# A change to a kernel

A Trainium2 kernel in raw Bass. Each change is traced through the code before it is run; then its result is given, and at the end why.

## The inputs

From the reference program:

~~~python
kernel_name = 'mk_seq_preln_d1_jaxref_r8_221f88'
~~~

The reference program's inputs, by name, type and shape:

~~~text
L0_attn_x: float32 [4, 1024, 128]
L0_attn_dn_g: float32 [128]
L0_attn_dn_b: float32 [128]
L0_attn_gates_w: float32 [128, 384]
L0_attn_gates_b: float32 [384]
L0_attn_lr_w: float32 [128, 1]
L0_attn_lr_b: float32 [1]
L0_attn_out_w: float32 [128, 128]
L0_attn_out_b: float32 [128]
L0_attn_mn_g: float32 [128]
L0_attn_mn_b: float32 [128]
L0_attn_w1: float32 [128, 128]
L0_attn_b1: float32 [128]
L0_attn_w2: float32 [128, 128]
L0_attn_b2: float32 [128]
L0_ffn_gate_w: float32 [8, 128]
L0_ffn_expert_w: float32 [8, 128, 128]
~~~

## The kernel

This version passes the check below. Parts that the changes do not touch are left out, as marked.

~~~python
from contextlib import ExitStack
import concourse.bass as bass
from concourse import mybir
P = 128
Q = 32
EPS = 1e-5
ALU = mybir.AluOpType
ACT = mybir.ActivationFunctionType
AX_X = mybir.AxisListType.X
AX_XY = mybir.AxisListType.XY
F32 = mybir.dt.float32
I32 = mybir.dt.int32
def delta_block_kernel(
    nc: bass.Bass,
    x: bass.AP, dn_g: bass.AP, dn_b: bass.AP, gates_w: bass.AP, gates_b: bass.AP,
    lr_w: bass.AP, lr_b: bass.AP, out_w: bass.AP, out_b: bass.AP,
    mn_g: bass.AP, mn_b: bass.AP, w1: bass.AP, b1: bass.AP, w2: bass.AP, b2: bass.AP,
    gate_w: bass.AP, expert_w: bass.AP,
    out: bass.AP,
):
    NS, L, C = x.shape
    E, F, _ = expert_w.shape
    T = L // P
    NB = P // Q
    TN = T * NS
    NG = 2
    TG = T // NG
    GN = TG * NS
    VW = C + 1
    EH = E // 2
    KW = Q // 2
    assert C == P and F == P and NS == 4 and TN == Q and E == 8 and GN == KW
    PARTS = ((0, 1), (1, 2), (2, 3), (3, 4), (4, 6), (6, 8))
    PART = [j for j, (lo, hi) in enumerate(PARTS) for _ in range(lo, hi)]
    ALL, LOW, HIGH = (0, 1, 2, 3), (0, 1), (2, 3)
    XH_POOL = [()] + [LOW] * (TG - 1) + [(0, 1, 2)] * TG
    XH_ACT = [LOW] + [(2,)] * (TG - 1) + [()] * TG
    XH_DVE = [HIGH] + [(3,)] * (T - 1)
    x_v = x.rearrange("n (t p) c -> p t n c", p=P)
    out_v = out.rearrange("n (t p) c -> p t n c", p=P)
    with ExitStack() as ctx:
        def sb(name, shape, dtype=F32):
            return ctx.enter_context(nc.sbuf_tensor(name, shape, dtype))
        def sem(name):
            return ctx.enter_context(nc.semaphore(name))
        ps = ctx.enter_context(nc.psum_tensor("ps", [P, 8, 512], F32))
        def tiles(bank):
            return ps[:, bank, :].rearrange("p (n c) -> p n c", n=NS)
        def rows(t):
            return t.rearrange("p n c -> p (n c)")
# ... lines 51 to 67 left out
        COLS = (slice(0, 2 * F), slice(2 * F, 5 * F + E), slice(5 * F + E, 8 * F + E))
# ... lines 69 to 131 left out
        ya_ready, za_ready, y64_ready = sem("ya_ready"), sem("za_ready"), sem("y64_ready")
        yb_ready, zb_ready, t12_ready = [[sem(f"{name}_ready{g}") for g in range(2)] for name in ("yb", "zb", "t12")]
        ks_mm, rv_ready, w_mm, w_ready, lrw_ready = (sem("ks_mm"), sem("rv_ready"), sem("w_mm"), sem("w_ready"),
                                                     sem("lrw_ready"))
        s_mm, s_ready, m_mm = sem("s_mm"), sem("s_ready"), sem("m_mm")
# ... lines 137 to 139 left out
        dl_mm, h2_ready, xb_ready = sem("dl_mm"), sem("h2_ready"), sem("xb_ready")
        hst_done, hmv_done, hsd_done, hrr_done, hnb_done = (sem("hst_done"), sem("hmv_done"), sem("hsd_done"),
                                                            sem("hrr_done"), sem("hnb_done"))
        tn_ready, tT_mm, tT_ready = sem("tn_ready"), sem("tT_mm"), sem("tT_ready")
        hid_mm, hid_ready, out_mm, x1_ready = sem("hid_mm"), sem("hid_ready"), sem("out_mm"), sem("x1_ready")
# ... lines 145 to 149 left out
        def parts(j):
            m, w = Q - 1 - j, j // 2 + 1
            top = m if m * w < Q else (m + 1) // 2
            return [(half, lo, hi) for half, lo, hi in ((0, j + 1, j + 1 + top), (1, j + 1 + top, Q)) if hi > lo]
        ELIM = 4 + sum(2 * len(parts(j)) for j in range(Q - 1))
        PREP_BANK = (4, 4, 4, 4, 4, 5)
        def expert(e):
            if e < 2:
                return ps[:, 3, :].rearrange("p (n c) -> p n c", n=2)[:, :, e * F:e * F + F]
            if e < 5:
                return ps[:, 4:6, E + (e - 2) * F:E + (e - 1) * F]
            return ps[:, 6:8, (e - 5) * F:(e - 4) * F]
        block = ctx.enter_context(nc.Block())
        def earlier(eng, semaphore, value):
            if value > 0:
                eng.wait_ge(semaphore, value)
        def joined(eng, pair, t):
            if t > TG:
                eng.wait_ge(pair[1], t - TG)
            elif t > 0:
                eng.wait_ge(pair[0], t)
        def diagonal(t):
            return t[:, :, :].rearrange("p a b -> p (a b)")[:, 0:Q * Q:Q + 1]
        def span(of):
            return slice(of[0], of[-1] + 1)
        def upto(t, of):
            return NS * t + of[-1] + 1
        def by_block(t, g, r, b, lo=0, hi=TG):
            return t[r, TG * g + lo:TG * g + hi, :, Q * b:Q * b + Q].rearrange("p t n c -> p (t n) c")
        def both(n):
            return ps[:, 4 + n // 2, 2 * C * (n % 2):2 * C * (n % 2) + 2 * C]
        @block.sync
        def _(sp):
# ... lines 183 to 196 left out
            for t in range(T):
                if t == TG - 1:
                    continue
                sp.wait_ge(g_ready, t + 1)
                for b in LOW if t == TG - 2 else range(NB):
                    r = slice(Q * b, Q * b + Q)
                    sp.dma_start(gd[t // TG][r, t % TG * NS:t % TG * NS + NS, :],
                                 gg_all[r, t, :, Q * b:Q * b + Q]).then_inc(gd_sent[t // TG], 16)
            sp.wait_ge(tt_clear, 2)
            for g in range(NG):
                sp.wait_ge(dT_done, g + 1)
                def turned(b):
                    r = slice(Q * b, Q * b + Q)
                    return by_block(tt_all, g, r, b, 1), dT_all[g][r, NS:GN]
                def plain(b):
                    r = slice(Q * b, Q * b + Q)
                    return by_block(da_all, g, r, b, 1), d_all[g][r, NS:GN]
                for (dst, src), sent in ((turned(1), odd_sent), (turned(3), odd_sent), (plain(0), even_sent),
                                         (turned(2), even_sent), (plain(1), rest_sent), (turned(0), rest_sent)):
                    sp.dma_start(dst, src).then_inc(sent[g], 16)
            for t in range(T - 1):
                sp.wait_ge(added, t + 1)
                sp.dma_start(out_v[:, t], x_all[:, t]).then_inc(stored, 16)
            for half, ready, value in ((0, added, T), (1, last_added, 1)):
                sp.wait_ge(ready, value)
                n = slice(2 * half, 2 * half + 2)
                sp.dma_start(out_v[:, T - 1, n], x_all[:, T - 1, n]).then_inc(stored, 16)
            sp.wait_ge(stored, 16 * (T + 1))
        @block.gpsimd
        def _(pool):
            nc.gpsimd.memset(ident[:], 0.0).then_inc(zeroed, 1)
            nc.gpsimd.memset(cent[:], 1.0 / C).then_inc(zeroed, 1)
            nc.gpsimd.memset(onec[:], 1.0)
            nc.gpsimd.memset(epsc[:], EPS).then_inc(consts_ready, 1)
            pool.wait_ge(zeroed, 1)
            nc.gpsimd.affine_select(out=ident[:], in_=ident[:], compare_op=ALU.not_equal, fill=1.0, base=0,
                                    pattern=[[-1, P]], channel_multiplier=1).then_inc(ident_ready, 1)
            pool.wait_ge(ident_ready, 1)
            pool.wait_ge(zeroed, 2)
            nc.gpsimd.tensor_tensor(cent[:], ident[:], cent[:], ALU.subtract).then_inc(cent_ready, 1)
            for g in range(NG):
                nc.gpsimd.memset(xi[g][:], 0.0).then_inc(xi_ready, 1)
            nc.gpsimd.memset(da_all[0:Q, :, :, Q:2 * Q].rearrange("p t n c -> p (t n) c"), 0.0).then_inc(da_clear, 1)
            for t in range(5, T):
                last = nc.gpsimd.memset(tt_all[:, t], 0.0)
            last.then_inc(tt_clear, 1)
            for t in range(1, T):
                pool.wait_ge(rr_done, PART[t] + 1)
                for n in XH_POOL[t]:
                    nc.gpsimd.tensor_scalar(xh[:, t, n], x_all[:, t, n], mv[:, 0, t, n, 0:1], rr[:, t, 1, n:n + 1],
                                            ALU.subtract, ALU.mult).then_inc(xh_pool, 1)
            pool.wait_ge(g_loaded, 16 * 2)
            pool.wait_ge(v_loaded, 16 * 5)
            nc.gpsimd.tensor_scalar(bmean[:], dnb.broadcast_to([P, P]), 1.0 / C, None, ALU.mult).then_inc(scaled_w, 1)
            for of in (slice(0, C), slice(2 * C, 3 * C + 1)):
                nc.gpsimd.tensor_scalar(gall[:, of], wall[:, of], dng, None, ALU.mult).then_inc(scaled_w, 1)
            pool.wait_ge(tt_dve, NG)
            pool.wait_ge(w_loaded, 16 * 8)
            nc.gpsimd.tensor_scalar(bob[:], bob[:], 1.0 / C, None, ALU.mult).then_inc(bo_ready, 1)
            pool.wait_ge(xT_mm, T)
            for t in range(T):
                for n in LOW:
                    last = nc.gpsimd.tensor_scalar(h_all[:, t, n], x_all[:, t, n], mv[:, 0, t, n, 0:1], rr[:, t, 0, n:n + 1],
                                                   ALU.subtract, ALU.mult)
                last.then_inc(h_pool, 1)
            def xb2_(t):
                pool.wait_ge(h_pool, t + 1)
                pool.wait_ge(h_dve, t + 1)
                nc.gpsimd.tensor_tensor(x_all[:, t], x_all[:, t], b2s[:, :].unsqueeze(1).broadcast_to([P, NS, C]),
                                        ALU.add).then_inc(xb2_ready, 1)
            def xb_(t, of=ALL):
                pool.wait_ge(h2_ready, upto(t, of))
                pool.wait_ge(xb2_ready, t + 1)
                nc.gpsimd.tensor_tensor(x_all[:, t, span(of)], x_all[:, t, span(of)], h_all[:, t, span(of)],
                                        ALU.add).then_inc(xb_ready, len(of))
            def add_(t):
                pool.wait_ge(scaled, t + 1)
                n = span(LOW if t == T - 1 else ALL)
                nc.gpsimd.tensor_tensor(x_all[:, t, n], x_all[:, t, n], sel[t % 2][:, n], ALU.add).then_inc(added, 1)
            for t in range(TG):
                xb2_(t)
            xb_(0, LOW)
            xb_(0, HIGH)
            xb_(1)
            for t in range(T):
                if TG <= t + 2 < T:
                    xb2_(t + 2)
                if t + 2 < T:
                    xb_(t + 2)
                if t > 0:
                    add_(t - 1)
            add_(T - 1)
        @block.scalar
        def _(act):
            act.dma_start(wall[:, C:2 * C], gates_w[:, C:2 * C]).then_inc(k_loaded, 16)
            for dst, src in ((dng, dn_g.unsqueeze(1)), (dnb, dn_b.unsqueeze(1))):
                act.dma_start(dst, src).then_inc(g_loaded, 16)
            act.dma_start(bkc, gates_b[C:2 * C].unsqueeze(1)).then_inc(k_loaded, 16)
            def root(j):
                lo, hi = PARTS[j]
                act.wait_ge(ab_done, j + 1)
                nc.scalar.activation(sd[:, lo:hi], ab[:, lo:hi], ACT.Sqrt).then_inc(sd_done, 1)
            def xh_(t):
                act.wait_ge(nb_done, PART[t] + 1)
                for n in XH_ACT[t]:
                    nc.scalar.activation(xh[:, t, n], x_all[:, t, n], ACT.Identity, bias=nb[:, t, 1, n:n + 1],
                                         scale=rr[:, t, 1, n:n + 1]).then_inc(xh_act, 1)
            def xnT_(t):
                act.wait_ge(xT_mm, t + 1)
                nc.scalar.activation(rows(xnT_all[:, t]), ps[:, 0, :], ACT.Identity, bias=onec[:, 0:1]).then_inc(xnT_ready, 1)
            def kT_(t):
                act.wait_ge(kT_mm, t + 1)
                nc.scalar.activation(rows(kT_all[:, t]), ps[:, 1, :], ACT.Identity, bias=kb).then_inc(kT_ready, 1)
            def k_(t):
                act.wait_ge(k_mm, t + 1)
                nc.scalar.copy(rows(k_all[:, t]), ps[:, 4 + t // TG, :]).then_inc(k_ready, 1)
            def gg_(t):
                act.wait_ge(g_mm, t + 1)
                if t in (TG - 2, TG - 1):
                    for b in (3,) if t == TG - 2 else (2, 3):
                        r = slice(Q * b, Q * b + Q)
                        last = nc.scalar.copy(gd[0][r, t * NS:t * NS + NS, :], tiles(2 + t % 2)[r, :, Q * b:Q * b + Q])
                    last.then_inc(gd_act, 1)
                if t == TG - 1:
                    act.wait_ge(gd_copied, 1)
                nc.scalar.copy(rows(gg_all[:, t]), ps[:, 2 + t % 2, :]).then_inc(g_ready, 1)
            def v_(t):
                b = 4 if t == T - 1 else 2 * (t % 2)
                act.wait_ge(v_mm, t + 1)
                nc.scalar.copy(v_all[:, t].rearrange("p (b n) c -> p b (n c)", b=2), ps[:, b:b + 2, 0:2 * VW]).then_inc(v_ready, 1)
            def nkl_(g):
                act.wait_ge(lt_done, g + 1)
                nc.scalar.activation(nkl[g][:], diagonal(lt), ACT.Sqrt).then_inc(nkl_done, 1)
            root(0)
            xh_(0)
            act.wait_ge(g_loaded, 16 * 2)
            act.wait_ge(k_loaded, 16 * 2)
            nc.scalar.mul(gall[:, C:2 * C], wall[:, C:2 * C], dng).then_inc(scaled_k, 1)
            root(1)
            act.wait_ge(consts_ready, 1)
            xnT_(0)
            xh_(1)
            root(2)
            act.wait_ge(kb_ready, 1)
            for t in range(T):
                if t == TG - 2:
                    root(4)
                kT_(t)
                if t == TG - 1:
                    root(5)
                if t + 1 < T:
                    xnT_(t + 1)
                if t == 0:
                    root(3)
                if t + 2 < TG:
                    xh_(t + 2)
                if t >= TG:
                    k_(t - TG)
                gg_(t)
                if t == TG:
                    nkl_(0)
            def prep(j):
# ... lines 359 to 366 left out
                elif j == 4:
                    nc.scalar.copy(ewC[:, 0:2 * F], ps[:, PREP_BANK[j], 0:2 * F])
                    last = nc.scalar.copy(ewC[:, 2 * F + E:4 * F + E], ps[:, PREP_BANK[j], 2 * F:4 * F])
                else:
                    last = nc.scalar.copy(ewC[:, 4 * F + E:8 * F + E], ps[:, PREP_BANK[j], :])
                last.then_inc(prep_ready, 1)
            def plain_place(g):
                act.wait_ge(d_done, g + 1)
                nc.scalar.copy(by_block(da_all, g, slice(0, Q), 0, 0, 1), d_all[g][0:Q, 0:NS]).then_inc(tt_act, 1)
            def turned_place(g, b):
                act.wait_ge(dT_done, g + 1)
                act.wait_ge(tt_clear, 2)
                r = slice(Q * b, Q * b + Q)
                nc.scalar.copy(by_block(tt_all, g, r, b, 0, 1), dT_all[g][r, 0:NS]).then_inc(tt_act, 1)
            def ya(t):
                act.wait_ge(ya_mm, t + 1)
                nc.scalar.copy(yT[t % 2][0:Q].rearrange("p n c -> p (n c)"), ps[0:Q, 6, 0:NS * Q]).then_inc(ya_ready, 1)
            def yb(t):
                act.wait_ge(yb_mm, t + 1)
                nc.scalar.copy(yT[t % 2][2 * Q:3 * Q].rearrange("p n c -> p (n c)"),
                               ps[2 * Q:3 * Q, 7, 0:NS * Q]).then_inc(yb_ready[0], 1)
            def za(t):
                act.wait_ge(za_mm, t + 1)
                nc.scalar.mul(tt_all[0:Q, t, :, Q:2 * Q], ps[0:Q, 6, NS * Q:2 * NS * Q].rearrange("p (n c) -> p n c", n=NS), -1.0)
                nc.scalar.mul(da_all[Q:2 * Q, t, :, 0:Q],
                              ps[Q:2 * Q, 6, 2 * NS * Q:3 * NS * Q].rearrange("p (n c) -> p n c", n=NS), -1.0).then_inc(za_ready, 1)
            def zb(t):
                act.wait_ge(zb_mm, t + 1)
                nc.scalar.mul(tt_all[2 * Q:3 * Q, t, :, 3 * Q:4 * Q],
                              ps[2 * Q:3 * Q, 7, NS * Q:2 * NS * Q].rearrange("p (n c) -> p n c", n=NS),
                              -1.0).then_inc(zb_ready[0], 1)
            def y64_(t):
                act.wait_ge(y64_mm, t + 1)
                nc.scalar.copy(rows(y64[t % 2][:, :, :]), ps[0:2 * Q, 7, 0:2 * NS * Q]).then_inc(y64_ready, 1)
            def t12(t):
                act.wait_ge(t12_mm, t + 1)
                nc.scalar.mul(tt_all[0:2 * Q, t, :, 2 * Q:4 * Q],
                              ps[0:2 * Q, 7, 2 * NS * Q:4 * NS * Q].rearrange("p (n c) -> p n c", n=NS),
                              -1.0).then_inc(t12_ready[0], 1)
            def rv0(n):
                act.wait_ge(nk_done, 1)
                act.wait_ge(v_ready, 1)
                nc.scalar.mul(rv[:, n], v_all[:, 0, n, 0:C], nk[0][:, n:n + 1]).then_inc(rv_ready, 1)
            act.wait_ge(wv_mm, 1)
            nc.scalar.copy(wvc[:], ps[:, 6, 0:VW]).then_inc(wv_ready, 1)
            v_(0)
            prep(0)
            v_(1)
            prep(1)
            k_(4)
            for n in range(NS):
                rv0(n)
            v_(2)
            prep(2)
            k_(5)
            v_(3)
            prep(3)
            k_(6)
            v_(4)
            k_(7)
            plain_place(0)
            ya(0)
            yb(0)
            v_(5)
            turned_place(0, 2)
            zb(0)
            za(0)
            turned_place(0, 0)
            v_(6)
            y64_(0)
            ya(1)
            yb(1)
            t12(0)
            zb(1)
            v_(7)
            def w_(t, n):
                act.wait_ge(w_mm, t * NS + n + 1)
                nc.scalar.copy(ww[t % 2][:, n, 0:C], ps[:, n, C:2 * C]).then_inc(w_ready, 1)
            def lrw(t, n):
                act.wait_ge(w_ready, t * NS + n + 1)
                nc.scalar.mul(ww[t % 2][:, n, C:2 * C], ww[t % 2][:, n, 0:C], v_all[:, t, n, C:VW]).then_inc(lrw_ready, 1)
            def s_(t, pair):
                act.wait_ge(s_mm, 2 * t + pair + 1)
                nc.scalar.copy(sm[:, 2 * pair:2 * pair + 2],
                               ps[:, 4 + pair, :].rearrange("p (n c) -> p n c", n=2)[:, :, 0:C]).then_inc(s_ready, 1)
            for n in range(NS):
                w_(0, n)
            za(1)
            y64_(1)
            s_(0, 0)
            s_(0, 1)
            t12(1)
            for n in range(NS):
                lrw(0, n)
            ya(2)
            yb(2)
            nkl_(1)
            for t in range(1, TG - 1):
                w_(t, 0)
                w_(t, 1)
                lrw(t, 0)
                w_(t, 2)
                lrw(t, 1)
                w_(t, 3)
                lrw(t, 2)
                zb(t + 1)
                lrw(t, 3)
                za(t + 1)
                s_(t, 0)
                y64_(t + 1)
                s_(t, 1)
                t12(t + 1)
                if t + 2 < TG:
                    ya(t + 2)
                    yb(t + 2)
            plain_place(1)
            turned_place(1, 2)
            turned_place(1, 0)
            for t in range(TG - 1, T - 1):
                if t >= TG:
                    ya(t + 1)
                w_(t, 0)
                w_(t, 1)
                lrw(t, 0)
                w_(t, 2)
                lrw(t, 1)
                if t == TG - 1:
                    ya(t + 1)
                w_(t, 3)
                lrw(t, 2)
                lrw(t, 3)
                za(t + 1)
                s_(t, 0)
                if t == TG - 1:
                    s_(t, 1)
                    y64_(t + 1)
                else:
                    y64_(t + 1)
                    s_(t, 1)
            t = T - 1
            for n in LOW:
                act.wait_ge(w_mm, t * NS + n + 1)
                nc.scalar.mul(ww[t % 2][:, n, C:2 * C], ps[:, n, C:2 * C], v_all[:, t, n, C:VW]).then_inc(lrw_ready, 1)
            for pair, of in enumerate((LOW, HIGH)):
                act.wait_ge(m_mm, pair + 1)
                nc.scalar.copy(mm[:, span(of)], ps[:, 4 + pair, :].rearrange("p (n c) -> p n c", n=2)[:, :, C:2 * C]
                               ).then_inc(mm_ready, 1)
            act.wait_ge(mw_mm, 1)
            nc.scalar.copy(mw[:, 0:2], tiles(6)[:, 0:2]).then_inc(mw_ready[0], 1)
            def hroot(t, of=ALL):
                act.wait_ge(hmv_done, upto(t, of))
                nc.scalar.activation(sd2[:, 0, t, span(of)], mv[:, 1, t, span(of), 1], ACT.Sqrt,
                                     bias=epsc[:, 0:1]).then_inc(hsd_done, len(of))
            def xroot(t):
                act.wait_ge(xmv_done, t + 1)
                nc.scalar.activation(sd2[:, 1, t], mv[:, 2, t, :, 1], ACT.Sqrt, bias=epsc[:, 0:1]).then_inc(xsd_done, 1)
            def tn_(t, of):
                act.wait_ge(hnb_done, upto(t, of))
                earlier(act, tT_mm, NS * (t - 1))
                for n in of:
                    nc.scalar.activation(tn[t % 2][:, n], h_all[:, t, n], ACT.Identity, bias=nb2[:, t, n:n + 1],
                                         scale=rr2[:, 0, t, n:n + 1]).then_inc(tn_ready, 1)
            def tT_(t, of=ALL, bank=1):
                act.wait_ge(tT_mm, upto(t, of))
                earlier(act, hid_mm, NS * (t - 1))
                nc.scalar.activation(rows(tT[t % 2][:, span(of)]), rows(tiles(bank)[:, span(of)]), ACT.Identity, bias=mnb,
                                     scale=mng).then_inc(tT_ready, len(of))
            def hid_(t, of=ALL, bank=2):
                act.wait_ge(hid_mm, upto(t, of))
                earlier(act, out_mm, NS * (t - 1))
                nc.scalar.activation(rows(hid[t % 2][:, span(of)]), rows(tiles(bank)[:, span(of)]), ACT.Relu,
                                     bias=b1c).then_inc(hid_ready, len(of))
            def x1T_(t, of=ALL, bank=1):
                act.wait_ge(x1T_mm, upto(t, of))
                nc.scalar.copy(rows(x1T[t % 2][:, span(of)]), rows(tiles(bank)[:, span(of)])).then_inc(x1T_ready, len(of))
            def default(t, pair):
                i = 2 * t + pair
                act.wait_ge(ex_mm, 3 * i + 1)
                earlier(act, added, t - 1)
                nc.scalar.copy(sel[t % 2][:, 2 * pair:2 * pair + 2], expert(0)).then_inc(default_set, 1)
            def scale(t, of=ALL):
                act.wait_ge(picked, (E - 1) * (2 * t + of[-1] // 2 + 1))
                act.wait_ge(xrr_done, t + 1)
                for n in of:
                    last = nc.scalar.mul(sel[t % 2][:, n], sel[t % 2][:, n], rr2[:, 1, t, n:n + 1])
                last.then_inc(scaled, 1)
            hroot(0, LOW)
            tn_(0, LOW)
            hroot(0, HIGH)
            prep(4)
            tT_(0, LOW)
            tn_(0, HIGH)
            hid_(0, LOW)
            tT_(0, HIGH, 6)
            hroot(1)
            prep(5)
            hid_(0, HIGH, 7)
            tn_(1, LOW)
            x1T_(0, LOW)
            tn_(1, HIGH)
            x1T_(0, HIGH, 6)
            tT_(1)
            for t in range(T):
                if 0 < t < T - 1:
                    tT_(t + 1)
                xroot(t)
                if t == 0:
                    hroot(2)
                default(t, 0)
                if 0 < t < T - 2:
                    hroot(t + 2)
                if t + 1 < T:
                    hid_(t + 1)
                if t + 2 < T:
                    tn_(t + 2, ALL)
                if t > 0:
# ... lines 583 to 588 left out
        def _(dve):
# ... lines 590 to 614 left out
            def scales(j):
                lo, hi = PARTS[j]
                dve.wait_ge(sd_done, j + 1)
                nc.vector.reciprocal(rr[:, lo:hi], sd[:, lo:hi]).then_inc(rr_done, 1)
                dve.wait_ge(rr_done, j + 1)
                for which in range(2):
                    last = nc.vector.scalar_tensor_tensor(nb[:, lo:hi, which], mv[:, 0, lo:hi, :, 0], -1.0, rr[:, lo:hi, which],
                                                          ALU.mult, ALU.mult)
                last.then_inc(nb_done, 1)
            def xh_(t):
                dve.wait_ge(rr_done, PART[t] + 1)
                for n in XH_DVE[t]:
                    nc.vector.tensor_scalar(xh[:, t, n], x_all[:, t, n], mv[:, 0, t, n, 0:1], rr[:, t, 1, n:n + 1],
                                            ALU.subtract, ALU.mult).then_inc(xh_dve, 1)
# ... lines 629 to 654 left out
            def prepare(g):
                if g == 0:
                    dve.wait_ge(gd_sent[0], 16 * (NB * (TG - 2) + len(LOW)))
                    dve.wait_ge(gd_copied, 1)
                    dve.wait_ge(gd_act, 2)
                else:
                    dve.wait_ge(gd_sent[1], 16 * NB * TG)
                    dve.wait_ge(nkl_done, 1)
# ... lines 663 to 699 left out
            def plain_(g):
                dve.wait_ge(elim, ELIM * (g + 1))
                nc.vector.transpose(d_all[g][:].rearrange("p t (k q) -> p k q t", q=2),
                                    xi[g][:].rearrange("p r k -> p k r")).then_inc(d_done, 1)
            def turned(g):
                dve.wait_ge(d_done, g + 1)
                nc.vector.transpose(dT_all[g][:].rearrange("p t r -> p (t r)"),
                                    d_all[g][:].rearrange("p t r -> p (t r)")).then_inc(dT_done, 1)
            def place(g):
                dve.wait_ge(tt_clear, 2)
                dve.wait_ge(dT_done, g + 1)
                for b in (1, 3):
                    r = slice(Q * b, Q * b + Q)
                    nc.vector.tensor_copy(by_block(tt_all, g, r, b, 0, 1), dT_all[g][r, 0:NS])
                nc.vector.tensor_copy(by_block(da_all, g, slice(Q, 2 * Q), 1, 0, 1), d_all[g][Q:2 * Q, 0:NS]).then_inc(tt_dve, 1)
            def norms(g):
                dve.wait_ge(nkl_done, g + 1)
                nc.vector.transpose(nk[g][:], nkl[g][:]).then_inc(nk_done, 1)
            def yb(t):
                dve.wait_ge(yb_mm, t + 1)
                nc.vector.tensor_copy(yT[t % 2][2 * Q:3 * Q].rearrange("p n c -> p (n c)"),
                                      ps[2 * Q:3 * Q, 7, 0:NS * Q]).then_inc(yb_ready[1], 1)
            def zb(t):
                dve.wait_ge(zb_mm, t + 1)
                nc.vector.tensor_scalar(tt_all[2 * Q:3 * Q, t, :, 3 * Q:4 * Q],
                                        ps[2 * Q:3 * Q, 7, NS * Q:2 * NS * Q].rearrange("p (n c) -> p n c", n=NS), -1.0, None,
                                        ALU.mult).then_inc(zb_ready[1], 1)
            def t12(t):
                dve.wait_ge(t12_mm, t + 1)
                nc.vector.tensor_scalar(tt_all[0:2 * Q, t, :, 2 * Q:4 * Q],
                                        ps[0:2 * Q, 7, 2 * NS * Q:4 * NS * Q].rearrange("p (n c) -> p n c", n=NS), -1.0, None,
                                        ALU.mult).then_inc(t12_ready[1], 1)
            def rv_(t, n):
                at = t % TG * NS + n
                dve.wait_ge(ks_mm, (t - 1) * NS + n + 1)
                nc.vector.scalar_tensor_tensor(rv[:, n], v_all[:, t, n, 0:C], nk[t // TG][:, at:at + 1], ps[:, n, 0:C],
                                               ALU.mult, ALU.subtract).then_inc(rv_ready, 1)
            def h_(t):
                for n in HIGH:
                    last = nc.vector.tensor_scalar(h_all[:, t, n], x_all[:, t, n], mv[:, 0, t, n, 0:1], rr[:, t, 0, n:n + 1],
                                                   ALU.subtract, ALU.mult)
                last.then_inc(h_dve, 1)
            def rv_all(t):
                for n in range(NS):
                    rv_(t, n)
            prepare(0)
            eliminate(0, 0, 14)
            norms(0)
            eliminate(0, 14, Q - 1)
            plain_(0)
            turned(0)
            place(0)
            prepare(1)
            eliminate(1, 0, 10)
            dve.wait_ge(nk_done, 1)
            dve.wait_ge(v_ready, T)
            rv_all(1)
            eliminate(1, 10, 22)
            rv_all(2)
            eliminate(1, 22, Q - 1)
            plain_(1)
            turned(1)
            rv_all(3)
            place(1)
            yb(TG)
            norms(1)
            zb(TG)
            dve.wait_ge(nk_done, NG)
            dve.wait_ge(xT_mm, T)
            rv_all(TG)
            t12(TG)
            for t in range(TG, T):
                if t > TG:
                    rv_all(t)
                if t + 1 < T:
                    yb(t + 1)
                    zb(t + 1)
                h_(2 * (t - TG))
                h_(2 * (t - TG) + 1)
                if t + 1 < T:
                    t12(t + 1)
            t = T - 1
            for n in HIGH:
                dve.wait_ge(w_mm, t * NS + n + 1)
                nc.vector.tensor_scalar(ww[t % 2][:, n, C:2 * C], ps[:, n, C:2 * C], v_all[:, t, n, C:VW], None,
                                        ALU.mult).then_inc(lrw_last, 1)
            dve.wait_ge(mw_mm, 2)
            nc.vector.tensor_copy(mw[:, 2:4], tiles(1)[:, 2:4]).then_inc(mw_ready[1], 1)
            dve.wait_ge(bo_ready, 1)
            for pair, (bank, of) in enumerate(((7, LOW), (3, HIGH))):
                dve.wait_ge(gn_mm, pair + 1)
                nc.vector.tensor_tensor(gn[:, span(of)], tiles(bank)[:, span(of)],
                                        bob[:, :].unsqueeze(1).broadcast_to([P, 2, C]), ALU.add).then_inc(gn_ready[pair], 1)
            def h2_(t, of=ALL, bank=0):
                dve.wait_ge(dl_mm, upto(t, of))
                dve.wait_ge(h_pool, t + 1)
                dve.wait_ge(h_dve, t + 1)
                nc.vector.tensor_tensor(h_all[:, t, span(of)], tiles(bank)[:, span(of)], h_all[:, t, span(of)],
                                        ALU.add).then_inc(h2_ready, len(of))
            def hstats(t, of=ALL):
                dve.wait_ge(h2_ready, upto(t, of))
                for n in of:
                    last = nc.vector.bn_stats(st[:, 1, t, n], h_all[:, t, n])
                last.then_inc(hst_done, len(of))
            def haggr(t, of=ALL):
                dve.wait_ge(hst_done, upto(t, of))
                for n in of:
                    last = nc.vector.bn_aggr(mv[:, 1, t, n], st[:, 1, t, n])
                last.then_inc(hmv_done, len(of))
            def hscale(t, of=ALL):
                dve.wait_ge(hsd_done, upto(t, of))
                nc.vector.reciprocal(rr2[:, 0, t, span(of)], sd2[:, 0, t, span(of)]).then_inc(hrr_done, len(of))
            def hbias(t, of=ALL):
                dve.wait_ge(hrr_done, upto(t, of))
                nc.vector.scalar_tensor_tensor(nb2[:, t, span(of)], mv[:, 1, t, span(of), 0], -1.0, rr2[:, 0, t, span(of)],
                                               ALU.mult, ALU.mult).then_inc(hnb_done, len(of))
            def x1_(t, of=ALL, bank=2):
                dve.wait_ge(out_mm, upto(t, of))
                dve.wait_ge(xb_ready, upto(t, of))
                nc.vector.tensor_tensor(x_all[:, t, span(of)], tiles(bank)[:, span(of)], x_all[:, t, span(of)],
                                        ALU.add).then_inc(x1_ready, len(of))
            def xstats(t, of):
                dve.wait_ge(x1_ready, upto(t, of))
                for n in of:
                    last = nc.vector.bn_stats(st[:, 2, t, n], x_all[:, t, n])
                last.then_inc(xst_done, len(of))
            def xaggr(t):
                dve.wait_ge(xst_done, NS * (t + 1))
                for n in range(NS):
                    last = nc.vector.bn_aggr(mv[:, 2, t, n], st[:, 2, t, n])
                last.then_inc(xmv_done, 1)
            def xscale(t):
                dve.wait_ge(xsd_done, t + 1)
                nc.vector.reciprocal(rr2[:, 1, t], sd2[:, 1, t]).then_inc(xrr_done, 1)
            def choose(t, pair):
                i = 2 * t + pair
                of = slice(2 * pair, 2 * pair + 2)
                scores = ps[:, 4:6, 0:E]
                dve.wait_ge(ex_mm, 3 * i + 2)
                nc.vector.tensor_reduce(mx[t % 2][:, of], scores, AX_X, ALU.max).then_inc(max_done, 1)
                dve.wait_ge(max_done, i + 1)
                nc.vector.tensor_tensor(mask[t % 2][:, of], scores, mx[t % 2][:, of].unsqueeze(2).broadcast_to([P, 2, E]),
                                        ALU.is_equal).then_inc(mask_ready, 1)
            def pick(t, pair, j):
                e, i = j + 1, 2 * t + pair
                n = slice(2 * pair, 2 * pair + 2)
                if j == 0:
                    dve.wait_ge(mask_ready, i + 1)
                    dve.wait_ge(default_set, i + 1)
                else:
                    dve.wait_ge(picked, (E - 1) * i + j)
                if e == 5:
                    dve.wait_ge(ex_mm, 3 * i + 3)
                nc.vector.copy_predicated(
                    sel[t % 2][:, n], mask[t % 2][:, n, E - 1 - e].unsqueeze(2).broadcast_to([P, 2, F]),
                    expert(e)).then_inc(picked, 1)
            h2_(0, LOW)
            hstats(0, LOW)
            haggr(0, LOW)
            h2_(0, HIGH, 3)
            hscale(0, LOW)
            hbias(0, LOW)
            hstats(0, HIGH)
            haggr(0, HIGH)
# ... lines 864 to 922 left out
        def _(pe):
            def turn(bank, src, ready, of=ALL, by=1):
                for n in of:
                    last = nc.tensor.transpose(tiles(bank)[:, n], src(n), ident[:])
                last.then_inc(ready, by)
            def four(bank, lhsT, rhs, ready, of=ALL, by=1):
                for n in of:
                    last = nc.tensor.matmul(tiles(bank)[:, n], lhsT(n), rhs(n), start=True, stop=True)
                last.then_inc(ready, by)
            def xT_(t):
                for of, done in ((XH_ACT, xh_act), (XH_DVE, xh_dve), (XH_POOL, xh_pool)):
                    earlier(pe, done, sum(len(of[i]) for i in range(t + 1)))
                earlier(pe, xnT_ready, t)
                turn(0, lambda n: xh[:, t, n], xT_mm)
            def kT_(t):
                pe.wait_ge(xnT_ready, t + 1)
                earlier(pe, kT_ready, t)
                nc.tensor.matmul(ps[:, 1, :], gall[:, C:2 * C], rows(xnT_all[:, t]), start=True, stop=True).then_inc(kT_mm, 1)
            def k_(t):
                pe.wait_ge(kT_ready, t + 1)
                earlier(pe, k_ready, t)
                turn(4 + t // TG, lambda n: kT_all[:, t, n], k_mm)
            def gram(t):
                pe.wait_ge(kT_ready, t + 1)
                earlier(pe, g_ready, t - 1)
                four(2 + t % 2, lambda n: kT_all[:, t, n], lambda n: kT_all[:, t, n], g_mm)
            def v_(t, of=ALL):
                b = 4 if t == T - 1 else 2 * (t % 2)
                earlier(pe, v_ready, t - 1)
                for n in of:
                    last = nc.tensor.matmul(ps[:, b + n // 2, VW * (n % 2):VW * (n % 2) + VW], xnT_all[:, t, n], wvc[:],
                                            start=True, stop=True)
                if NS - 1 in of:
                    last.then_inc(v_mm, 1)
            def folded(dst, of, ready):
                nc.tensor.matmul(dst, cent[:], gall[:, of], start=True, stop=False)
                nc.tensor.matmul(dst, bmean[:], wall[:, of], start=False, stop=False)
                nc.tensor.matmul(dst, oner[:], ball[:, of], start=False, stop=True).then_inc(ready, 1)
            def prep(j):
# ... lines 962 to 971 left out
                if j < 3:
                    turn(4, lambda n: ew[:, E - 1 - (EH * (j - 1) + n)], prep_mm)
                else:
                    nc.tensor.matmul(ps[:, 4, 0:E], cent[:], gwT[:], start=True, stop=True).then_inc(prep_mm, 1)
            def expert_(q):
                nc.tensor.matmul(ps[:, 4 + q, :], cent[:], ewT[:, EH * q:EH * q + EH, :].rearrange("p e f -> p (e f)"),
                                 start=True, stop=False)
            def expert_one(q):
                nc.tensor.matmul(ps[:, 4 + q, :], cent[:], ident[:, :].unsqueeze(1).broadcast_to([P, EH, F]),
                                 start=False, stop=True).then_inc(prep_mm, 1)
            def ya(t):
                if t % TG == 0:
                    pe.wait_ge(tt_dve, t // TG + 1)
                else:
                    pe.wait_ge(odd_sent[t // TG], 16 * 2)
                earlier(pe, za_ready, t)
                joined(pe, zb_ready, t)
                for n in range(NS):
                    for bank, lo, ready in ((6, 0, ya_mm), (7, 2 * Q, yb_mm)):
                        hi = lo + Q
                        last = nc.tensor.matmul(ps[lo:lo + Q, bank, n * Q:n * Q + Q], gg_all[hi:hi + Q, t, n, lo:lo + Q],
                                                tt_all[hi:hi + Q, t, n, hi:hi + Q], start=True, stop=True)
                        if n == NS - 1:
                            last.then_inc(ready, 1)
            def za(t):
                s = t % 2
                if t % TG == 0:
                    pe.wait_ge(tt_act, 3 * (t // TG) + 1)
                else:
                    pe.wait_ge(even_sent[t // TG], 16 * 2)
                pe.wait_ge(ya_ready, t + 1)
                joined(pe, yb_ready, t + 1)
                for n in range(NS):
                    lower = nc.tensor.matmul(ps[2 * Q:3 * Q, 7, (NS + n) * Q:(NS + n + 1) * Q],
                                             d_all[t // TG][2 * Q:3 * Q, t % TG * NS + n], yT[s][2 * Q:3 * Q, n],
                                             start=True, stop=True)
                    if n == NS - 1:
                        lower.then_inc(zb_mm, 1)
                    nc.tensor.matmul(ps[0:Q, 6, (NS + n) * Q:(NS + n + 1) * Q], da_all[0:Q, t, n, 0:Q], yT[s][0:Q, n],
                                     start=True, stop=True)
                    upper = nc.tensor.matmul(ps[Q:2 * Q, 6, (2 * NS + n) * Q:(2 * NS + n + 1) * Q], yT[s][0:Q, n],
                                             da_all[0:Q, t, n, 0:Q], start=True, stop=True)
                    if n == NS - 1:
                        upper.then_inc(za_mm, 1)
            def y64_(t):
                joined(pe, zb_ready, t + 1)
                joined(pe, t12_ready, t)
                if t % TG == 0:
                    pe.wait_ge(tt_act, 3 * (t // TG) + 2)
                for n in range(NS):
                    last = nc.tensor.matmul(ps[0:2 * Q, 7, 2 * n * Q:2 * (n + 1) * Q], gg_all[2 * Q:4 * Q, t, n, 0:2 * Q],
                                            tt_all[2 * Q:4 * Q, t, n, 2 * Q:4 * Q], start=True, stop=True)
                last.then_inc(y64_mm, 1)
            def t12(t):
                pe.wait_ge(y64_ready, t + 1)
                pe.wait_ge(za_ready, t + 1)
                pe.wait_ge(da_clear, 1)
                if t % TG == 0:
                    pe.wait_ge(tt_act, 3 * (t // TG) + 3)
                else:
                    pe.wait_ge(rest_sent[t // TG], 16 * 2)
                for n in range(NS):
                    last = nc.tensor.matmul(ps[0:2 * Q, 7, 2 * (NS + n) * Q:2 * (NS + n + 1) * Q], da_all[:, t, n],
                                            y64[t % 2][:, n], start=True, stop=True)
                last.then_inc(t12_mm, 1)
# ... lines 1037 to 1053 left out
            pe.wait_ge(wv_ready, 1)
            pe.wait_ge(kT_ready, T)
            pe.wait_ge(g_ready, T)
            v_(0)
            prep(0)
            v_(1)
            prep(1)
            k_(4)
            v_(2)
            prep(2)
            k_(5)
            v_(3)
            prep(3)
            k_(6)
            v_(4)
            k_(7)
            v_(5)
            ya(0)
            v_(6, LOW)
            za(0)
            v_(6, HIGH)
            y64_(0)
            ya(1)
            pe.wait_ge(k_ready, T)
            pe.wait_ge(prep_ready, 4)
            v_(7, LOW)
            t12(0)
            za(1)
            v_(7, HIGH)
            def ks(t, n):
                pe.wait_ge(s_ready, 2 * (t - 1) + n // 2 + 1)
                nc.tensor.matmul(ps[:, n, 0:C], kT_all[:, t, n], sm[:, n], start=True, stop=True).then_inc(ks_mm, 1)
            def w_(t, n):
                pe.wait_ge(rv_ready, t * NS + n + 1)
                if n == 0:
                    joined(pe, t12_ready, t + 1)
                nc.tensor.matmul(ps[:, n, C:2 * C], tt_all[:, t, n], rv[:, n], start=True, stop=True).then_inc(w_mm, 1)
            def s_(t, n, of=slice(0, 2 * C)):
                if of.stop == C:
                    pe.wait_ge(w_ready, t * NS + n + 1)
                elif t == T - 1 and n in HIGH:
                    pe.wait_ge(lrw_last, n - 1)
                else:
                    pe.wait_ge(lrw_ready, t * NS + n + 1)
                last = nc.tensor.matmul(both(n)[:, of], k_all[:, t, n], ww[t % 2][:, n, of],
                                        start=t == 0 and n % 2 == 0 and of.start == 0, stop=True, skip_group_check=True)
                if of.start == 0 and n % 2 == 1:
                    last.then_inc(s_mm, 1)
                elif t == T - 1 and n % 2 == 1:
                    last.then_inc(m_mm, 1)
            FIRST, SECOND = slice(0, C), slice(C, 2 * C)
            pe.wait_ge(v_ready, T - 1)
            for n in range(NS):
                w_(0, n)
            y64_(1)
            pe.wait_ge(v_ready, T)
            for n in range(NS):
                s_(0, n, FIRST)
            t12(1)
            for t in range(1, T):
                for n in range(NS):
                    ks(t, n)
                if t == TG:
                    t12(t)
                if t + 1 < T and t + 1 != TG:
                    ya(t + 1)
                for n in range(NS):
                    w_(t, n)
                if t == 1:
                    for n in range(NS):
                        s_(0, n, SECOND)
                if t + 1 == T:
                    continue
                if t + 1 == TG:
                    ya(t + 1)
                else:
                    za(t + 1)
                for n in LOW:
                    s_(t, n)
                if t + 1 == TG:
                    za(t + 1)
                else:
                    y64_(t + 1)
                for n in HIGH:
                    s_(t, n)
                if t + 1 == TG:
                    y64_(t + 1)
                else:
                    t12(t + 1)
            for n in range(NS):
                s_(T - 1, n, SECOND)
            pe.wait_ge(w_loaded, 16 * 8)
            for pair, of in enumerate((LOW, HIGH)):
                pe.wait_ge(mm_ready, pair + 1)
                four((6, 1)[pair], lambda n: mm[:, n], lambda n: wqT[:], mw_mm, of)
            for pair, (bank, of) in enumerate(((7, LOW), (3, HIGH))):
                pe.wait_ge(mw_ready[pair], 1)
                four(bank, lambda n: mw[:, n], lambda n: wo[:], gn_mm, of)
            def delta(t, of=ALL, bank=0):
                earlier(pe, h2_ready, NS * t if t > 1 else 2 * t)
                four(bank, lambda n: xnT_all[:, t, n], lambda n: gn[:, n], dl_mm, of, len(of))
            def tT_(t, of=ALL, bank=1):
                pe.wait_ge(tn_ready, upto(t, of))
                earlier(pe, x1T_ready, NS * t)
                turn(bank, lambda n: tn[t % 2][:, n], tT_mm, of, len(of))
            def hid_(t, of=ALL, bank=2):
                pe.wait_ge(tT_ready, upto(t, of))
                earlier(pe, x1_ready, NS * t)
                nc.tensor.matmul(rows(tiles(bank)[:, span(of)]), w1s[:], rows(tT[t % 2][:, span(of)]), start=True,
                                 stop=True).then_inc(hid_mm, len(of))
            def out_(t, of=ALL, bank=2):
                pe.wait_ge(hid_ready, upto(t, of))
                four(bank, lambda n: hid[t % 2][:, n], lambda n: w2s[:], out_mm, of, len(of))
            def x1T_(t, of=ALL, bank=1):
                pe.wait_ge(x1_ready, upto(t, of))
                pe.wait_ge(tT_ready, upto(t, of))
                turn(bank, lambda n: x_all[:, t, n], x1T_mm, of, len(of))
            def experts(t, pair, third):
                i = 2 * t + pair
                pe.wait_ge(x1T_ready, NS * t + 2 * pair + 2)
                earlier(pe, picked, (E - 1) * (i - 1) + (1, 4, 7)[third])
                of = COLS[third]
                w = of.stop - of.start
                for n in range(2):
                    dst = ps[:, 3, n * w:n * w + w] if third == 0 else ps[:, 2 + 2 * third + n, 0:w]
                    last = nc.tensor.matmul(dst, x1T[t % 2][:, 2 * pair + n], ewC[:, of], start=True, stop=True)
                last.then_inc(ex_mm, 1)
            pe.wait_ge(gn_ready[0], 1)
            delta(0, LOW)
            pe.wait_ge(gn_ready[1], 1)
            delta(0, HIGH, 3)
            expert_(0)
            delta(1)
            expert_one(0)
            tT_(0, LOW)
            expert_(1)
            hid_(0, LOW)
            tT_(0, HIGH, 6)
            expert_one(1)
            out_(0, LOW)
            hid_(0, HIGH, 7)
            x1T_(0, LOW)
            out_(0, HIGH, 7)
            delta(2)
            x1T_(0, HIGH, 6)
            pe.wait_ge(prep_ready, 6)
            experts(0, 0, 0)
            for t in range(T):
                if t + 1 < T:
                    tT_(t + 1)
                if t > 0:
                    experts(t, 0, 0)
                if 0 < t < T - 1:
                    hid_(t + 1)
                experts(t, 0, 1)
                if t == 0:
                    hid_(t + 1)
                if t + 3 < T:
                    delta(t + 3)
                experts(t, 0, 2)
                if t + 1 < T:
                    out_(t + 1)
# ... lines 1216 to 1220 left out
_INS = ["x", "dn_g", "dn_b", "gates_w", "gates_b", "lr_w", "lr_b", "out_w", "out_b", "mn_g", "mn_b", "w1", "b1", "w2", "b2"]
def kernel(**inputs):
# ... lines 1223 to 1228 left out
    for name in [f"L0_attn_{n}" for n in _INS] + ["L0_ffn_gate_w", "L0_ffn_expert_w"]:
        a = _np.ascontiguousarray(inputs[name])
        arrays[f"in_{name}_dram"] = a
        args.append(nc.dram_tensor(f"in_{name}_dram", a.shape, _mybir.dt.from_np(a.dtype), kind="ExternalInput").ap())
    shape = inputs["L0_attn_x"].shape
    args.append(nc.dram_tensor("out_dram", shape, _mybir.dt.float32, kind="ExternalOutput").ap())
# ... lines 1235 to 1238 left out
~~~

## The check

Each version is built for the chip and then run in the instruction-level simulator with its race detector on. The run must end, and the outputs must be finite and agree with the reference within bounds. A version can fail by a data race, a semaphore race, a deadlock, NaN or inf, wrong values, a read of memory that it has not written, or a refusal by the build. The simulator fills memory that was never written with NaN and refuses most reads of bytes that still belong to an earlier tile.

## Change 1, to the kernel above

~~~diff
--- before.py
+++ after.py
@@ -462,19 +462,17 @@
             yb(2)
             nkl_(1)
             for t in range(1, TG - 1):
-                w_(t, 0)
-                w_(t, 1)
+                for n in range(NS):
+                    w_(t, n)
+                zb(t + 1)
+                za(t + 1)
                 lrw(t, 0)
-                w_(t, 2)
+                s_(t, 0)
                 lrw(t, 1)
-                w_(t, 3)
-                lrw(t, 2)
-                zb(t + 1)
-                lrw(t, 3)
-                za(t + 1)
-                s_(t, 0)
                 y64_(t + 1)
                 s_(t, 1)
+                lrw(t, 2)
+                lrw(t, 3)
                 t12(t + 1)
                 if t + 2 < TG:
                     ya(t + 2)
@@ -485,24 +483,27 @@
             for t in range(TG - 1, T - 1):
                 if t >= TG:
                     ya(t + 1)
-                w_(t, 0)
-                w_(t, 1)
-                lrw(t, 0)
-                w_(t, 2)
-                lrw(t, 1)
+                for n in range(NS):
+                    w_(t, n)
                 if t == TG - 1:
                     ya(t + 1)
-                w_(t, 3)
-                lrw(t, 2)
-                lrw(t, 3)
-                za(t + 1)
+                    lrw(t, 0)
+                else:
+                    za(t + 1)
                 s_(t, 0)
                 if t == TG - 1:
                     s_(t, 1)
+                    za(t + 1)
+                    for n in range(1, NS):
+                        lrw(t, n)
                     y64_(t + 1)
                 else:
+                    lrw(t, 0)
+                    s_(t, 1)
+                    lrw(t, 1)
                     y64_(t + 1)
-                    s_(t, 1)
+                    lrw(t, 2)
+                    lrw(t, 3)
             t = T - 1
             for n in LOW:
                 act.wait_ge(w_mm, t * NS + n + 1)
@@ -1128,14 +1129,14 @@
                     ya(t + 1)
                 else:
                     za(t + 1)
-                for n in LOW:
-                    s_(t, n)
+                for n in range(NS):
+                    s_(t, n, FIRST)
                 if t + 1 == TG:
                     za(t + 1)
                 else:
                     y64_(t + 1)
-                for n in HIGH:
-                    s_(t, n)
+                for n in range(NS):
+                    s_(t, n, SECOND)
                 if t + 1 == TG:
                     y64_(t + 1)
                 else:
~~~

### Trace

1. The diff, hunk by hunk.
 - ACT, loop `t in range(1, TG - 1)`: all four `w_` first, then `zb`, `za`, `lrw 0`, `s_ 0`, `lrw 1`, `y64_`, `s_ 1`, `lrw 2`, `lrw 3`, `t12`. It touches `ww`, `sm`, banks 0 to 7, `w_ready`, `lrw_ready`, `s_ready`.
 - ACT, loop `t in range(TG - 1, T - 1)`: at t = TG-1 the order becomes `w_`x4, `ya`, `lrw 0`, `s_ 0`, `s_ 1`, `za`, `lrw 1..3`, `y64_`. Later trips have `za`, `s_ 0`, `lrw 0`, `s_ 1`, `lrw 1`, `y64_`, `lrw 2`, `lrw 3`.
 - PE: the full-width `s_(t, n)` is split into four `FIRST` products, then `za` or `y64_`, then four `SECOND` products, in banks 4 and 5.

2. Sizes. `TN == Q` and NS = 4 give T = 8 and TG = 4. The first ACT loop runs t = 1, 2; the second runs t = 3, 4, 5, 6. `both(n)` is bank 4 for n = 0, 1 and bank 5 for n = 2, 3. For n = 0, FIRST is columns 0:128 and SECOND 128:256; for n = 1 they are 256:384 and 384:512.

3. Do the semaphore counts survive? FIRST has `of.start == 0`, so n = 1 and n = 3 each raise `s_mm`: two per t, as `s_mm, 2 * t + pair + 1` expects. SECOND raises nothing for t < 7, and `m_mm` remains with t = 7. FIRST waits `w_ready >= 4t+n+1`; SECOND waits `lrw_ready >= 4t+n+1`. Each t still yields four increments of each in n order, so the counts hold.

4. Is accumulation intact? `start` is true only for t = 0, even n, FIRST. That clears the bits of banks 4 and 5 once; SECOND at t = 0 overwrites columns whose bits are clear, and later trips add. The operands at t >= 1 have the same shapes and dtypes as the existing t = 0 split, and each output stays in one bank. The values are unharmed.

5. Is there a deadlock at t = 1? PE runs ks, `ya(2)`, w x4, `s_(0, n, SECOND)`, `za(2)`, FIRST x4, `y64_(2)`, SECOND x4, `t12(2)`. The ACT `zb(2)` and `za(2)` need PE `za(2)`, whose `ya_ready` 3 came from `ya(2)` ahead of the loop. ACT `s_(1,0)` needs `s_mm` 3, from FIRST n = 1, which needs only `w_ready` 6. ACT `y64_(2)` needs PE `y64_(2)`, ahead of SECOND, which waits on `zb_ready` 3 and `t12_ready` 2, both available. ACT `t12(2)` comes after `lrw 3`, which releases SECOND and then PE `t12(2)`. This trip completes.

6. t = 3: PE issues `ya(4)`, FIRST x4, `za(4)`, SECOND x4, `y64_(4)`. ACT has `ya(4)`, `lrw 0`, `s_ 0`, `s_ 1`, `za(4)`, the other `lrw`, `y64_(4)`. Every wait points backward. `joined(pe, yb_ready, 5)` takes the Vector count, raised by `yb(TG)`. Middle trip t = 5: PE issues `ya(6)`, w, `za(6)`, FIRST, `y64_(6)`, SECOND, `t12(6)`; ACT meets `ya`, w, `za`, `s_ 0`, `lrw 0`, `s_ 1`, `lrw 1`, `y64_`, `lrw 2`, `lrw 3`. The `zb` and `t12` copies are on Vector. There is no cycle; t = 6 is alike.

7. Is `ww` overwritten early? ACT `w_(2, n)` writes `ww[0]` after `w_mm` 9 and up. PE issued `s_(0, n, SECOND)` in trip 1, before those w products, and the Trainium skill's tensor engine page states that MATMULs start and complete in program order. The older reads are therefore done. For trip 3, SECOND of t = 1 also precedes `w_(3, n)` on PE.

8. Who reads banks 4 and 5 while SECOND writes? ACT `s_(t, 0)` reads `ps[:, 4 + pair, :]...[:, :, 0:C]`, so bank 4, columns 0:128 and 256:384. SECOND n = 0 writes bank 4, columns 128:256, on all partitions. The bytes are disjoint but the bank and quadrants are the same. The skill's PSUM page says a TensorE write with a ScalarE read of one bank and quadrant collides even at disjoint columns, and asks for semaphores by bank.

9. Does a wait separate them at t = 1? SECOND n = 0 waits `lrw_ready >= 5`, raised by `lrw(1, 0)`. On ACT that instruction comes before `s_(1, 0)`, so its completion says nothing of the read. Between FIRST and SECOND, PE `y64_(2)` waits for `zb_ready` and `t12_ready`, both raised before `lrw(1, 0)`. No wait on `s_ready` stands there; the next is in `ks(2, n)`, after SECOND. Nothing orders the pair.

10. Would the timing hide it? FIRST n = 1 is released by `w_ready` 6, early, so `s_mm` 3 is likely up before ACT reaches `s_(1, 0)`. PE `y64_(2)` can run under ACT `za(2)` and `lrw(1, 0)`. The end of `lrw(1, 0)` then releases SECOND n = 0 just as ACT turns to its bank 4 read.

11. The other SECOND products at t = 1: n = 1 waits for `lrw 1`, queued behind `s_(t, 0)` on the strict FIFO; n = 2 and n = 3 wait for `lrw 2` and `lrw 3`, behind the bank 5 read. Only n = 0 is exposed.

12. t = 2 repeats the exposure. At t = 3 `lrw 0` again precedes `s_ 0`, and PE `za(4)` waits only for `ya_ready`, `yb_ready` and `tt_act`, so it is open as well. For t = 4 to 6 `s_ 0` precedes `lrw 0`, and `s_ 1` precedes `lrw 1`, so those trips are sound.

13. The old split at t = 0 does not share this gap: its SECOND products follow `ks(1, 3)`, which waits `s_ready` 2, so both copies are complete. The old full-width product for t >= 1 wrote the bank wholly before `s_mm` rose.

14. Weighing: the counts, accumulation, `ww` reuse and liveness all hold. The one fault is the unordered PE write of SECOND n = 0 against the ACT read of bank 4, first met at t = 1 and again at t = 2 and 3. The values would probably be right by bytes, so the forecast is a PSUM bank conflict reported as a data race. The remaining doubt is whether disjoint columns of one bank are reported.

Verdict before the run: it fails with a data race (chance of passing: 14 in 100).

### Result

The version failed with a data race.

~~~text
PsumBankConflict: PSUM bank conflict (core 0): PE WRITE(ps) and the earlier Activation READ(ps) both use PSUM bank 4, partitions 0-31, and nothing orders them: the earlier instruction is Activation instruction #109 and engine PE is only synchronized with Activation instructions through #108.
Prior Instruction I-496 : ACT TensorCopy wait:S[s_mm]>=3 out=[dt.float32@sm_set:[[512, 128], [1, 256]]] in=[dt.float32@ps_set+2048:[[4096, 128], [256, 2], [1, 128]]]  update:S[s_ready]++1
Current Instruction I-2722 :  PE Matmult wait:S[lrw_ready]>=5 out=[dt.float32@ps_set+2176:[[4096, 128], [1, 128]]] in=[dt.float32@ww1_set+128:[[1024, 128], [1, 128]], dt.float32@k_all_set+512:[[4096, 128], [1, 128]]] start_tensor_calc=False stop_tensor_calc=True tile_size=(128, 128) tile_position=(0, 0) 
~~~

## Trying a fix

Step 9 found this fault: Activation instruction #109 is `s_(1, 0)`, reading bank 4 after `s_mm` 3, while the PE write waits `lrw_ready` 5, covering only #108, `lrw(1, 0)`. Step 12's t = 2 and 3 match; `lrw(t, 0)` must follow `s_(t, 0)` in both ACT loops.

~~~diff
--- before.py
+++ after.py
@@ -467,6 +467,6 @@
                 zb(t + 1)
                 za(t + 1)
+                s_(t, 0)
                 lrw(t, 0)
-                s_(t, 0)
                 lrw(t, 1)
                 y64_(t + 1)
@@ -488,5 +488,4 @@
                 if t == TG - 1:
                     ya(t + 1)
-                    lrw(t, 0)
                 else:
                     za(t + 1)
@@ -495,5 +494,5 @@
                     s_(t, 1)
                     za(t + 1)
-                    for n in range(1, NS):
+                    for n in range(NS):
                         lrw(t, n)
                     y64_(t + 1)
~~~

`lrw_ready` 4t+1 now rises behind the bank 4 copy on the ACT queue, so SECOND n = 0 is ordered after that read at t = 1, 2 and 3. `s_(t, 0)` needs only the FIRST products, which wait for `w_ready`, so no cycle appears; every count and the n order of `lrw` stay. At t = 3 all four `lrw` follow `za(4)`, which PE issues before SECOND. A hidden second conflict in left-out lines is the remaining risk, and it looks small. Chance of passing: 90 in 100.

The patched version passed the check.

The run confirms the cure: in trips 1 to 3 the SECOND product of n = 0 now follows the bank 4 copy; the patched version was not run on a chip. "must follow" is too strong, since a PE wait on `s_ready` before that product is another cure. The split stays. At t = 3 `lrw(3, 0)` also follows `s_(3, 1)` and `za(4)`, more order than needed. No hunk was tested alone.

## Why change 1 failed

The deciding rule is on the skill's PSUM page: two engines on one bank and quadrant have to be ordered, even at disjoint columns. Before the change the full-width `s_(t, n)` finished its bank before `s_mm` rose, and the next trip's `ks` waited for `s_ready`. By that page an overlap on a chip raises `PSUM_COLLISION` and mostly gives the reader wrong data; whether these two overlap was not run.

The trace in hindsight. The forecast was right, and steps 8 and 9 decided it. The failing run settles step 14's doubt: disjoint columns of one bank are reported. It stopped at t = 1, so the exposures of step 12 at t = 2 and t = 3 were not reported by a run. The patched version removes them too and keeps the split, which bears out steps 3 and 4 on counts and accumulation and, for its own ACT order, steps 5 and 6 on liveness, as far as the check reaches.

To carry over. When an accumulating matmul is split so that one half releases a reader on another engine, check that something orders the later half and that reader where they share a PSUM bank and quadrant. A count raised by an instruction queued before the read does not cover it; one raised by the completion of an engine instruction queued behind the read on the same engine does.
